# A change to a kernel

A Trainium2 kernel in raw Bass. Each change is traced through the code before it is run; then its result is given, and at the end why.

## The inputs

The reference program's inputs, by name, type and shape:

~~~text
x: float32 [3125, 256]
src: int32 [100000]
dst: int32 [100000]
edge_weight: float32 [100000]
L0_gnn_wq: float32 [256, 256]
L0_gnn_bq: float32 [256]
L0_gnn_wk: float32 [256, 256]
L0_gnn_bk: float32 [256]
L0_gnn_wv: float32 [256, 256]
L0_gnn_bv: float32 [256]
L0_gnn_ws: float32 [256, 256]
L0_gnn_bs: float32 [256]
L0_gnn_we: float32 [1, 1]
L0_gnn_be: float32 [1]
L0_gnn_g1: float32 [256]
L0_gnn_b1: float32 [256]
L0_gnn_g2: float32 [256]
L0_gnn_b2: float32 [256]
L0_gnn_w_ff1: float32 [256, 512]
L0_gnn_b_ff1: float32 [512]
L0_gnn_w_ff2: float32 [512, 256]
L0_gnn_b_ff2: float32 [256]
L0_ffn_router_w: float32 [32, 256]
L0_ffn_router_b: float32 [32]
L0_ffn_W1: float32 [32, 256, 64]
L0_ffn_b1: float32 [32, 64]
L0_ffn_W2: float32 [32, 64, 256]
L0_ffn_b2: float32 [32, 256]
~~~

## The kernel

This version passes the check below. Parts that the changes do not touch are left out, as marked.

~~~python
import concourse.bass as bass
from concourse import mybir
from contextlib import ExitStack
F32 = mybir.dt.float32
F32R = mybir.dt.float32r
BF16 = mybir.dt.bfloat16
I32 = mybir.dt.int32
U32 = mybir.dt.uint32
ALU = mybir.AluOpType
ACT = mybir.ActivationFunctionType
AX = mybir.AxisListType.X
N, D, E = 3125, 256, 100000
FF = 2 * D
NEXP, HID = 32, 64
EPS = 1e-5
RSQRT = float(0x5F3759DF)
NEWTON = 3
P = 128
TILE = 125
NT = N // TILE
KH = D // P
CHUNK = 128
SUB = 1
PC = 8
PP = 98
EROW = PC * CHUNK
NC = PP * PC
SPAN = SUB * CHUNK
PS = PC // SUB
NS = PP * PS
WIN = 5
NW = N // WIN
STEPS = -(-E // SPAN) + NW - 1
GROUP = 2
GC = GROUP * SUB
LOADG = 8
BODY = 2 * LOADG
NG = -(-STEPS // (BODY * GROUP)) * BODY
TURNS = NG // BODY
SLOTS = NG * GROUP
SBLK = SLOTS // P
HI, LO = 24, 131
ROW = HI * LO
MW = WIN * HI
KB = 448
NCOL = 7 * KB
DIST = 5
TABW = 2 * CHUNK + 3 * CHUNK // 2
BIG = 1e30
MAGIC = 12582912.0
SHIFT = 30.0
SCALE = float(D) ** -0.5
MT = (N + NEXP * (P - 1)) // P
ZROWS = -(-MT * P // (2 * TURNS * 12)) * 12
XROW = HID + 1
W_ROW = KH * HID + D + 1
SCH = [(c, KB) for c in range(0, NCOL, KB)]
TRG = [(g, min(4, NT - g)) for g in range(0, NT, 4)]
class Order:
    def __init__(self, eng, sem, per=None):
        self.eng, self.sem, self.per, self.base, self.n = eng, sem, per, 0, 0
    def begin(self, t):
        self.base, self.n = t * self.per, 0
    def end(self):
        assert self.n == self.per, (self.n, self.per)
    def __call__(self, ins, mark=None):
        ins.then_inc(self.sem, 1)
        self.n += 1
        self.eng.wait_ge(self.sem, self.base + self.n)
        if mark is not None:
            self.eng.sem_inc(mark, 1)
def gnn_moe(nc, x, src, dst, edge_weight, wq, bq, wk, bk, wv, bv, ws, bs, we, be, g1, b1, g2, b2,
            w_ff1, b_ff1, w_ff2, b_ff2, router_w, router_b, W1, eb1, W2, eb2, out):
    ctx = ExitStack()
    with ctx:
        def sb(name, shape, dt=F32):
            return ctx.enter_context(nc.sbuf_tensor(name, shape, dt))
        def sem(name):
            return ctx.enter_context(nc.semaphore(name))
        def sem2(name):
            return [sem(name + "0"), sem(name + "1")]
        edge_tab = nc.dram_tensor("edge_tab", [NC, TABW], F32)
        term_rows = nc.dram_tensor("term_rows", [3, SLOTS * SUB, CHUNK], BF16)
        dist_dram = nc.dram_tensor("dist_dram", [DIST, LO], BF16)
        last_lin = nc.dram_tensor("last_lin", [NW], U32)
        adj = nc.dram_tensor("adj", [SLOTS * WIN, ROW], F32)
        xs_dram = nc.dram_tensor("xs_dram", [2 * TURNS * ZROWS, D], F32)
        ys_dram = nc.dram_tensor("ys_dram", [MT * P, D], F32)
        w_dram = nc.dram_tensor("w_dram", [NEXP * P, W_ROW], F32)
        q_dram = nc.dram_tensor("q_dram", [NT, P, KH * TILE], F32)
        ident = sb("ident", [P, P])
        ones = sb("ones", [P, P])
        iota_row = sb("iota_row", [P, LO])
        step_col = sb("step_col", [P, SBLK])
        win_col = sb("win_col", [P, NW // TILE])
        pmod = sb("pmod", [P, 1])
        dist_line = sb("dist_line", [1, DIST, LO], BF16)
        dist_rhs = sb("dist_rhs", [DIST, LO], BF16)
        before = sb("before", [P, P])
        zeros = sb("zeros", [P, D + 1])
        wq_sb = sb("wq_sb", [P, KH, D])
        wk_sb = sb("wk_sb", [P, KH, D])
        wv_sb = sb("wv_sb", [P, KH, D])
        ws_sb = sb("ws_sb", [P, KH, D])
        wf1_sb = sb("wf1_sb", [P, KH, FF])
        wf2_sb = sb("wf2_sb", [P, FF // P, D])
        rw_sb = sb("rw_sb", [P, KH, NEXP])
        bq_col = sb("bq_col", [P, KH])
        bqs_col = sb("bqs_col", [P, KH])
        bk_col = sb("bk_col", [P, KH])
        bf1_col = sb("bf1_col", [P, FF // P])
        rows = {}
        for nm, src_ap, n in (("bv", bv, D), ("bs", bs, D), ("g1", g1, D), ("b1", b1, D), ("g2", g2, D),
                              ("b2", b2, D), ("bf2", b_ff2, D), ("rb", router_b, NEXP), ("be", be, 1),
                              ("we", we.rearrange("a b -> (a b)"), 1)):
            rows[nm] = (sb(nm + "_row", [P, n]), src_ap)
        row = {k: v[0] for k, v in rows.items()}
        with nc.sbuf_tensor("kT", [P, KH, NCOL], F32) as kT, nc.sbuf_tensor("tables", [P, KH * NCOL], F32) as tables:
# ... lines 119 to 123 left out
        V = V_buf[0:TILE, :].rearrange("p (t d) -> p t d", d=D)
        x1 = sb("x1", [TILE, NT, D])
        ARENA = 19260
        arena = sb("arena", [P, ARENA])
        at = [0]
        def view(cols, rows_=P):
            at[0] += cols
            assert at[0] <= ARENA, at[0]
            return arena[0:rows_, at[0] - cols:at[0]]
        step_space = at[0]
        w_e, neg_e = view(EROW, PP), view(EROW + 1, PP)
        F_e, B_e, t_e, dstf = (view(EROW, PP) for _ in range(4))
        di, si = view(EROW, PP).bitcast(I32), view(EROW, PP).bitcast(I32)
        srcf, hi_e, sq_e, sqh_e = F_e, neg_e, w_e, B_e
        edges_only = at[0]
        tab_e = view(PC * TABW, PP).rearrange("p (k c) -> p k c", k=PC)
        codes_o, vals_o = tab_e[:, :, 0:CHUNK], tab_e[:, :, CHUNK:2 * CHUNK]
        terms_o = tab_e[:, :, 2 * CHUNK:TABW].bitcast(BF16).rearrange("p k (c e) -> p k c e", c=3)
        edges_end = at[0]
        gath = arena[:, 0:SBLK * SUB * TABW].rearrange("p (b u c) -> p b u c", b=SBLK, u=SUB)
        assert SBLK * SUB * TABW <= edges_only
        cmp_o = view(NS)
        s_row, o_row, iota_c = view(NS), view(NS), view(NS)
        cmp_s = cmp_o
        diag_flat = view(SBLK * P)
        diag = diag_flat.rearrange("p (b e) -> p b e", b=SBLK)
        s_diag = diag_flat[0:PP, 0:NS]
        e_diag = diag_flat[0:PP, NS:NS + 4 * PP]
        diag_c, diag_e = s_diag.rearrange("p (b e) -> p b e", b=PS), e_diag.rearrange("p (b e) -> p b e", b=4)
        c_row = view(SLOTS)
        code_tab, nval_tab = (tables[:, i * SLOTS * SUB:(i + 1) * SLOTS * SUB] for i in range(2))
        keep_tab = tables[:, 2 * SLOTS * SUB:2 * SLOTS * SUB + SLOTS]
        h = view(2 * D, TILE).rearrange("p (s d) -> p s d", s=2)
        hT, qs = (view(2 * KH * TILE).rearrange("p (s k t) -> p s k t", s=2, k=KH) for _ in range(2))
        at[0] = step_space
        STAGES = 4
        Xs = view(STAGES * GC * MW).rearrange("p (s k m) -> p s k m", s=STAGES, k=GC)
        Ys = view(STAGES * GC * LO).rearrange("p (s k l) -> p s k l", s=STAGES, k=GC)
        stage = view(STAGES * GROUP * LO).rearrange("p (s k l) -> p s k l", s=STAGES, k=GROUP)
        assert at[0] <= SBLK * SUB * TABW
        at[0] = SBLK * SUB * TABW
        HELD = LOADG * GC
        LOADW = LOADG * GC * CHUNK
        dist_rows = view(LOADW)[0:DIST, :].bitcast(BF16).rearrange("p (s c) -> p s c", s=2)
        assert at[0] <= edges_end
        held = view(2 * HELD).rearrange("p (h c) -> p h c", h=2)
        step_end = at[0]
        at[0] = 0
        PT = view(2 * NT * TILE).rearrange("p (s j d) -> p s j d", s=2, j=NT)
        Z = view(2 * NCOL).rearrange("p (s c) -> p s c", s=2)
        A_sb = view(2 * ROW).rearrange("p (s c) -> p s c", s=2)
        assert at[0] - 2 * ROW >= step_end
        at[0] = 0
        def two(*shape):
            n = 2
            for d in shape:
                n *= d
            v = view(n)
            if len(shape) == 1:
                return v.rearrange("p (s c) -> p s c", s=2)
            return v.rearrange("p (s a c) -> p s a c", s=2, a=shape[0])
        gT, x1T, xfT = two(FF // P, TILE), two(KH, TILE), two(KH, TILE)
        x1c, xf = two(D), two(D)
        x_all = view(NT * D, TILE).rearrange("p (t d) -> p t d", d=D)
        xf_all = x_all
        owner = view(MT * NEXP).rearrange("p (j e) -> p j e", e=NEXP)
        RT = NT * NEXP
        k_flat = kT[:, :, :].rearrange("p k c -> p (k c)")
# ... lines 192 to 194 left out
        ES = 8
        xs, ws_e = (V_buf[:, a:a + ES * n].rearrange("p (s c) -> p s c", s=ES) for a, n in ((0, D), (ES * D, W_ROW + 1)))
        xsT, hid, ys = (view(ES * n).rearrange("p (s c) -> p s c", s=ES) for n in (KH * P, P, D))
        best, exp_of, pos = (view(NT, TILE) for _ in range(3))
        pos_i, own_row, oidx = view(NT, TILE).bitcast(U32), view(MT).bitcast(U32), view(ES).bitcast(U32)
        ntile, tincl, tbase, own = view(NEXP), view(NEXP), view(NEXP), view(MT)
        w1s, w2s = ws_e[:, :, 0:KH * HID], ws_e[:, :, KH * HID:W_ROW]
        fcol = sb("fcol", [P, PS])
# ... lines 203 to 217 left out
        def small(cols):
            small_at[0] += cols
            return wk_sb[0:TILE, 0, small_at[0] - cols:small_at[0]]
        st2, st3 = (small(2 * 6).rearrange("p (s c) -> p s c", s=2) for _ in range(2))
        mv2, mv3 = (small(2 * 2).rearrange("p (s c) -> p s c", s=2) for _ in range(2))
# ... lines 223 to 230 left out
        bank = [ctx.enter_context(nc.psum_tensor(f"bank{i}", [P, 512], F32)) for i in range(8)]
        XLOADS = 5
        (pads_set, dst_in, edges_in, scal_in, kv_params_in, params_in, pool_ord, consts_set, dist_in, ws_set,
         ones_set) = (sem(n) for n in (
            "pads_set", "dst_in", "edges_in", "scal_in", "kv_params_in", "params_in", "pool_ord", "consts_set",
            "dist_in", "ws_set", "ones_set"))
        dve_mark, pool_mark = sem("dve_mark"), sem("pool_mark")
        dve_ord, diag_set, rows_bc, dist_set = sem("dve_ord"), sem("diag_set"), sem("rows_bc"), sem("dist_set")
# ... lines 239 to 251 left out
        q_stored = sem2("q_stored")
        rows_in = sem2("rows_in")
        dist_done, x_ready, y_ready, prod_done, sum_ord, sums_ready = (sem(n) for n in (
            "dist_done", "x_ready", "y_ready", "prod_done", "sum_ord", "sums_ready"))
# ... lines 256 to 274 left out
        NWB = NW // TILE
        NCONST = 8
        x_t = x.rearrange("(t p) d -> p t d", p=TILE)
        xs_v, ys_v = (v.ap()[0:MT * P, :].rearrange("(j p) d -> p j d", p=P) for v in (xs_dram, ys_dram))
        out_t = out.rearrange("(t p) d -> p t d", p=TILE)
        adj_v = adj.ap().rearrange("(s d) (h l) -> (d h) s l", d=WIN, l=LO)
        q_v = q_dram.ap().rearrange("t p c -> p t c")
        edge_tab_v = edge_tab.ap().rearrange("(p k) c -> p k c", k=PC)
        def node_tile(v, t):
            return v[:, bass.ds(t, 1), :].rearrange("p t d -> p (t d)")
        R_LAG = 7
        KV_FIRST = 5
        def skewed(eng, front, back, pause=None):
            def pair(i):
                front(2 * i + 1, 1, i)
                back(2 * i, 0, i)
                front(2 * i + 2, 0, i + 1)
                back(2 * i + 1, 1, i)
# ... lines 293 to 306 left out
            def at_time(i, r):
                for step, lag in stages:
                    c = r - lag
                    if not (isinstance(i, int) and not 0 <= per * i + c < n):
                        step(per * i + c, c % per, i + c // per)
# ... lines 312 to 318 left out
        def staged(norm_, front, back):
            def step(t, s, u, v):
                if not (isinstance(t, int) and t + 1 >= NT):
                    front(t + 1, 1 - s, v)
                if not (isinstance(t, int) and t + 2 >= NT):
                    norm_(t + 2, s, u + 1)
                back(t, s, u)
# ... lines 326 to 329 left out
            step(1, 1, 0, 1)
            return step
        def each(eng, step):
            for t in range(3):
                step(t, t % 2, t // 2)
            with eng.Fori(1, NT // 2) as i:
                step(2 * i + 1, 1, i)
                step(2 * i + 2, 0, i + 1)
        def turns(eng, step):
            def turn(i):
                for j in range(BODY):
                    step(i * BODY + j, j, i)
            turn(0)
            with eng.Fori(1, TURNS - 1) as i:
                turn(i)
            turn(TURNS - 1)
        def wait_from(eng, s, value):
            if not (isinstance(value, int) and value <= 0):
                eng.wait_ge(s, value)
        def product_bank(j):
            return bank[j % 2 + 4 * (j % STAGES // 2)]
        def j_bank(first, s):
            return first + s % 2
        first_params, params = [], []
        for w_sb, w in ((wk_sb, wk), (wv_sb, wv), (wq_sb, wq), (ws_sb, ws)):
            first_params.append((w_sb[:, :, :], w.rearrange("(k p) n -> p k n", p=P)))
        for c_sb, v in ((bk_col, bk), (bq_col, bq)):
            first_params.append((c_sb[:, :], v.rearrange("(k p) -> p k", p=P)))
        for w_sb, w in ((wf1_sb, w_ff1), (wf2_sb, w_ff2)):
            params.append((w_sb[:, :, :], w.rearrange("(k p) n -> p k n", p=P)))
        params.append((bf1_col[:, :], b_ff1.rearrange("(k p) -> p k", p=P)))
        for nm in ("bv", "bs", "g1", "b1", "g2", "b2", "bf2", "rb"):
            params.append((rows[nm][0][:, :], rows[nm][1].partition_broadcast(P)))
        for k in range(KH):
            params.append((rw_sb[:, k, :], router_w[:, k * P:(k + 1) * P].rearrange("e p -> p e")))
        w_v = w_dram.ap().rearrange("(e r) c -> e r c", r=P)
        W2_AT = KH * HID
        w_parts = ((w_v[:, :, 0:W2_AT], W1.rearrange("e (p k) h -> e p (k h)", k=KH)),
                   (w_v[:, 0:HID, W2_AT:W2_AT + D], W2), (w_v[:, HID, W2_AT:W2_AT + D], eb2),
                   (w_v[:, 0:HID, W2_AT + D], eb1), (w_v[:, HID, W2_AT + D:W_ROW], eb2[:, 0:1]),
                   (w_v[:, XROW:P, W2_AT:W_ROW].rearrange("e r c -> r e c"),
                    zeros[0:P - XROW, :].unsqueeze(1).to_broadcast([P - XROW, NEXP, D + 1])))
        block = ctx.enter_context(nc.Block())
        @block.sync
        def _(sp):
            for i in range(XLOADS):
                c = slice(i * NT // XLOADS, (i + 1) * NT // XLOADS)
                sp.dma_start(V[:, c, :], x_t[:, c, :]).then_inc(nodes_in[i], 16)
            sp.wait_ge(pads_set, 3)
            whole = E // EROW
            cut = whole // 16 * 16
            for ap, dram, s in ((di, dst, dst_in), (w_e, edge_weight, edges_in), (si, src, edges_in)):
                v = dram[0:whole * EROW].rearrange("(p j) -> p j", j=EROW)
                sp.dma_start(ap[0:cut, 0:EROW], v[0:cut, :]).then_inc(s, 16)
                sp.dma_start(ap[cut:whole, 0:EROW], v[cut:whole, :]).then_inc(s, 16)
                sp.dma_start(ap[whole:whole + 1, 0:E - whole * EROW], dram[whole * EROW:E].unsqueeze(0)).then_inc(s, 16)
            sp.wait_ge(dist_set, 1)
            sp.dma_start(dist_dram.ap().rearrange("c l -> (c l)").unsqueeze(0),
                         dist_line[:, :, :].rearrange("o c l -> o (c l)")).then_inc(dist_in, 16)
            sp.wait_ge(dist_in, 16)
            sp.dma_start(dist_rhs[:, :], dist_dram.ap()).then_inc(dist_in, 16)
            sp.wait_ge(last_set, 1)
            sp.dma_start(last_lin.ap().rearrange("(b p) -> p b", p=TILE), wrow[0:TILE, :],
                         allow_slow_non_contiguous=True).then_inc(last_stored, 16)
            sp.wait_ge(last_stored, 16)
            spread = last_lin.ap().rearrange("(t a) -> a t", a=TILE // WIN)
            for b in range(WIN):
                sp.dma_start(arow0[b:TILE:WIN, :], spread, allow_slow_non_contiguous=True).then_inc(last_in, 16)
            sp.wait_ge(code_set, 1)
            sp.wait_ge(val_set, 1)
            sp.dma_start(edge_tab_v, tab_e[:, :, :]).then_inc(tab_stored, 16)
            for b in range(SBLK):
                sp.wait_ge(gath_in[b // 2], gathered[b // 2])
                for u in range(SUB):
                    sp.dma_start(term_rows.ap().rearrange("c (i u) e -> i c u e", u=SUB)[b * P:(b + 1) * P, :, u, :],
                                 gath[:, b, u, 2 * CHUNK:TABW].bitcast(BF16).rearrange("p (c e) -> p c e", c=3)
                                 ).then_inc(terms_stored, 16)
            def load_rows(n, s):
                sp.dma_start(dist_rows[2:DIST, s, :], term_rows.ap().rearrange("c i e -> c (i e)")[
                    :, bass.ds(n * LOADW, LOADW)]).then_inc(rows_in[s], 16)
            sp.wait_ge(terms_stored, 16 * SUB * SBLK)
            load_rows(0, 0)
            load_rows(1, 1)
            def load_q(t, s, u):
                wait_from(sp, q_split, t - 1)
                sp.dma_start(qT[:, s, :, :].rearrange("p k t -> p (k t)"),
                             q_v[:, bass.ds(t, 1), :].rearrange("p t c -> p (t c)")).then_inc(q_in[s], 16)
            sp.wait_ge(q_stored[0], 16 * (NT // 2 + 1))
            sp.wait_ge(q_stored[1], 16 * (NT // 2))
            for t in range(2):
                load_q(t, t, 0)
            sp.wait_ge(zeros_set, 1)
            def put(g, j, i):
                if j % LOADG == 0:
                    sp.dma_start(xs_dram.ap()[bass.ds((2 * i + j // LOADG) * ZROWS, ZROWS), :],
                                 zeros[0:ZROWS, 0:D]).then_inc(xs_zeroed, 16)
                if j % LOADG == LOADG - 2 and not (isinstance(i, int) and i == TURNS - 1):
                    sp.wait_ge(dist_done, g + 2)
                    load_rows(2 * i + j // LOADG + 2, j // LOADG)
                sp.wait_ge(sums_ready, g + 1)
                sp.dma_start(adj_v[:, bass.ds(g * GROUP, GROUP), :],
                             stage[0:MW, j % STAGES, :, :]).then_inc(stored[j % STAGES], 16)
            turns(sp, put)
# ... lines 433 to 441 left out
            for i in range(XLOADS):
                c = slice(i * NT // XLOADS, (i + 1) * NT // XLOADS)
                sp.dma_start(x_all[:, c, :], x_t[:, c, :]).then_inc(nodes_in[i], 16)
            sp.wait_ge(xs_stored, 16 * NT)
            def load_xs(j, s, u):
                wait_from(sp, xsT_ps, j - ES + 1)
                sp.dma_start(xs[:, s, :], node_tile(xs_v, j)).then_inc(xs_in[s], 16)
            def put_ys(j, s, u):
                sp.wait_ge(ys_set, j + 1)
                sp.dma_start(node_tile(ys_v, j), ys[:, s, :]).then_inc(ys_stored[s], 16)
            pipeline(sp, (load_xs, 0), (put_ys, 6), n=MT, per=ES)
            for i in range(XLOADS):
                c = slice(i * NT // XLOADS, (i + 1) * NT // XLOADS)
                sp.wait_ge(o_set, i + 1)
                sp.dma_start(out_t[:, c, :], x1[:, c, :]).then_inc(out_done, 16)
            sp.wait_ge(out_done, 16 * XLOADS)
        @block.gpsimd
        def _(pool):
            nc.gpsimd.memset(ident[:, :], 0.0).then_inc(pool_ord, 1)
            nc.gpsimd.memset(before[:, :], 1.0).then_inc(pool_ord, 1)
            nc.gpsimd.memset(zeros[:, :], 0.0).then_inc(zeros_set, 1)
            pool.wait_ge(pool_ord, 2)
            nc.gpsimd.affine_select(out=ident[:, :], in_=ident[:, :], compare_op=ALU.not_equal, fill=1.0, base=0,
                                    pattern=[[-1, P]], channel_multiplier=1).then_inc(consts_set, 1)
            nc.gpsimd.memset(ones[:, :], 1.0).then_inc(consts_set, 1)
            nc.gpsimd.iota(iota_c[:, :], [[1, PS], [PS, PP]], base=0, channel_multiplier=0,
                           allow_small_or_imprecise_dtypes=True).then_inc(consts_set, 1)
            nc.gpsimd.iota(iota_row[:, :], [[1, LO]], base=0, channel_multiplier=0,
                           allow_small_or_imprecise_dtypes=True).then_inc(consts_set, 1)
            nc.gpsimd.iota(step_col[:, :], [[P, SBLK]], base=0, channel_multiplier=1,
                           allow_small_or_imprecise_dtypes=True).then_inc(consts_set, 1)
            nc.gpsimd.iota(win_col[:, :], [[TILE, NWB]], base=0, channel_multiplier=1,
                           allow_small_or_imprecise_dtypes=True).then_inc(consts_set, 1)
            nc.gpsimd.memset(kT[:, :, N:NCOL], 0.0).then_inc(consts_set, 1)
            nc.gpsimd.memset(minus_half[:, :], -0.5).then_inc(consts_set, 1)
            pool.wait_ge(kv_params_in, 16 * len(first_params))
            pool.wait_ge(consts_set, NCONST)
            for k in range(KH):
                d = ws_sb[:, k, k * P:(k + 1) * P]
                nc.gpsimd.tensor_tensor(d, d, ident[:, :], ALU.add).then_inc(ws_set, 1)
            nc.gpsimd.affine_select(out=before[:, :], in_=before[:, :], compare_op=ALU.is_gt, fill=0.0, base=0,
                                    pattern=[[1, P]], channel_multiplier=-1).then_inc(ws_set, 1)
            pool.wait_ge(idx_set, 1)
            pool.wait_ge(tab_stored, 16)
            for b in range(SBLK):
                for u in range(SUB):
                    nc.gpsimd.indirect_dma_start(
                        gath[:, b, u, :], None, edge_tab.ap()[:, :],
                        bass.IndirectOffsetOnAxis(ap=cidx[:, u, b:b + 1], axis=0)).then_inc(gath_in[b // 2], 16)
            nc.gpsimd.memset(dist_rows[0:2, :, :], 1.0).then_inc(ones_set, 1)
            pool.wait_ge(arow_set, 1)
            pool.wait_ge(keep_set, 1)
            pool.wait_ge(q_stored[0], 16 * (NT // 2 + 1))
            pool.wait_ge(q_stored[1], 16 * (NT // 2))
            pool.wait_ge(tab_set, SBLK)
            pool.wait_ge(terms_stored, 16 * SUB * SBLK)
            def hold_codes(n, h):
                nc.gpsimd.tensor_copy(held[:, h, :], code_tab[:, bass.ds(n * HELD, HELD)]).then_inc(codes_held, 1)
            hold_codes(0, 0)
            def one_hots(g, j, i):
                h = j // LOADG
                if j % LOADG == 0:
                    pool.wait_ge(codes_held, 2 * i + h + 1)
                if j % LOADG == 2 and not (isinstance(i, int) and i == TURNS - 1 and h):
                    wait_from(pool, x_ready, g - 2)
                    hold_codes(2 * i + h + 1, 1 - h)
                wait_from(pool, prod_done, g - STAGES + 1)
                pool.sem_inc(pool_mark, 1)
                for k in range(GC):
                    c = j % LOADG * GC + k
                    ins = nc.gpsimd.tensor_scalar(Xs[:, j % STAGES, k, :], iota_row[:, 0:MW], held[:, h, c:c + 1], None,
                                                  ALU.is_equal)
                ins.then_inc(x_ready, 1)
# ... lines 515 to 519 left out
            def fetch(t, s, u):
                if isinstance(t, int) and t == 2:
                    for q in range(STAGES):
                        pool.wait_ge(stored[q], 16 * (NG // STAGES))
                wait_from(pool, p_ready, t - 1)
                nc.gpsimd.tensor_copy(gidx[0:TILE, s:s + 1], arow[0:TILE, bass.ds(t, 1)]).then_inc(gidx_set, 1)
                pool.wait_ge(gidx_set, t + 1)
                pool.sem_inc(pool_mark, 1)
                nc.gpsimd.indirect_dma_start(
                    A_sb[0:TILE, s, :], None, adj.ap()[0:early_rows if isinstance(t, int) and t < 2 else SLOTS * WIN, :],
                    bass.IndirectOffsetOnAxis(ap=gidx[0:TILE, s:s + 1], axis=0)).then_inc(a_in[s], 16)
            each(pool, fetch)
            def ffn_offset(t, s, u):
                pool.wait_ge(x1c_set, t + 1)
                pool.sem_inc(pool_mark, 1)
                nc.gpsimd.tensor_tensor(node_tile(x1, t), node_tile(x1, t), row["bf2"][0:TILE, :], ALU.add).then_inc(x1b_set, 1)
            def norm_offset(t, s, u):
                if isinstance(t, int) and t == 0:
                    for i in range(XLOADS):
                        pool.wait_ge(nodes_in[i], 32)
                nc.gpsimd.tensor_tensor(node_tile(x_all, t), node_tile(x_all, t), row["b2"][0:TILE, :], ALU.add).then_inc(xb_set, 1)
            def inverse_spread(rs, mv, s, done, t):
                nc.gpsimd.tensor_scalar_add(rs[:, s:s + 1], mv[:, s, 1:2], EPS).then_inc(done, 1)
                pool.wait_ge(done, 2 * t + 1)
                pool.sem_inc(pool_mark, 1)
                nc.gpsimd.tensor_tensor(rs[:, s:s + 1], rs[:, s:s + 1], minus_half[:, :], ALU.pow).then_inc(done, 1)
            def spread_2(t, s, u):
                pool.wait_ge(mv2_set, t + 1)
                pool.sem_inc(pool_mark, 1)
                inverse_spread(rs2, mv2, s, rs2_set, t)
            def spread_3(t, s, u):
                pool.wait_ge(mv3_set, t + 1)
                pool.sem_inc(pool_mark, 1)
                inverse_spread(rs3, mv3, s, rs3_set, t)
# ... lines 554 to 557 left out
            for t in range(NT):
                nc.gpsimd.indirect_dma_start(xs_dram.ap()[:, :], bass.IndirectOffsetOnAxis(ap=pos_i[:, t:t + 1], axis=0),
                                             xf_all[:, t, :], None).then_inc(xs_stored, 16)
            pool.wait_ge(w_made, 16 * len(w_parts))
            pool.wait_ge(own_set, 1)
            def weights(j, s, u):
                wait_from(pool, o_ps, j - ES + 1)
                nc.gpsimd.tensor_copy(oidx[:, s:s + 1], own_row[:, bass.ds(j, 1)]).then_inc(oidx_set, 1)
                pool.wait_ge(oidx_set, j + 1)
                pool.sem_inc(pool_mark, 1)
                nc.gpsimd.indirect_dma_start(ws_e[:, s, 0:W_ROW], None, w_dram.ap()[:, :],
                                             bass.IndirectOffsetOnAxis(ap=oidx[:, s:s + 1], axis=0)).then_inc(w_in[s], 16)
            pipeline(pool, (weights, 0), n=MT, per=ES)
            for s in range(ES):
                pool.wait_ge(ys_stored[s], 16 * (MT // ES))
            for i in range(XLOADS):
                for t in range(i * NT // XLOADS, (i + 1) * NT // XLOADS):
                    nc.gpsimd.indirect_dma_start(xf_all[:, t, :], None, ys_dram.ap()[:, :],
                                                 bass.IndirectOffsetOnAxis(ap=pos_i[:, t:t + 1], axis=0)).then_inc(gath_in[i], 16)
        @block.scalar
        def _(act):
# ... lines 579 to 588 left out
            def n_norm(t, s, u):
                wait_from(act, hT_ps, t - 1)
                nc.scalar.activation(h[:, s, :], node_tile(V, t), ACT.Identity, bias=nmr[:, bass.ds(t, 1)],
                                     scale=rstd[:, bass.ds(t, 1)]).then_inc(h_ready, 1)
            def n_front(t, s, u):
                act.wait_ge(hT_ps, t + 1)
                wait_from(act, vs_ps, t - 1)
                nc.scalar.copy(hT[:, s, :, :], bank[2 + s][:, 0:KH * TILE].rearrange("p (k t) -> p k t", k=KH)).then_inc(hT_ready, 1)
            def n_back(t, s, u):
                act.wait_ge(kq_ps, t + 1)
                for m in range(KH):
                    ins = nc.scalar.activation(kT[:, m, bass.ds(t * TILE, TILE)],
                                               bank[4 + s][:, m * TILE:(m + 1) * TILE], ACT.Identity, bias=bk_col[:, m:m + 1])
                ins.then_inc(k_ready, 1)
# ... lines 603 to 612 left out
                act.wait_ge(q_ready, t + 2)
                act.dma_start(q_v[:, bass.ds(t, 1), :].rearrange("p t c -> p (t c)"),
                              qs[:, s, :, :].rearrange("p k t -> p (k t)")).then_inc(q_stored[s], 16)
            step = staged(n_norm, n_front, n_back)
            def turn_of_nodes(i):
                step(2 * i, 0, i, i)
                step(2 * i + 1, 1, i, i + 1)
# ... lines 620 to 628 left out
            for b in range(SBLK):
                act.wait_ge(tabT_done, b + 1)
                ps = bank[6 + b % 2][:, 0:2 * SUB * P].rearrange("p (c u i) -> p c i u", c=2, u=SUB)
                def steps(tab):
                    return tab[:, b * SUB * P:(b + 1) * SUB * P].rearrange("p (i u) -> p i u", u=SUB)
                nc.scalar.copy(steps(code_tab), ps[:, 0, :, :])
                nc.scalar.mul(steps(nval_tab), ps[:, 1, :, :], -1.0).then_inc(tab_set, 1)
            def query_parts(t, s, u):
                act.wait_ge(q_in[s], 16 * (u + 1))
                wait_from(act, s_ready, len(SCH) * (t - 1))
                nc.scalar.copy(q_hi[:, s, :, :], qT[:, s, :, :]).then_inc(q_hi_set, 1)
            for t in range(2):
                query_parts(t, t, 0)
            act.wait_ge(terms_stored, 16 * SUB * SBLK)
            def columns(g, j, i):
                s, q = j % 2, j % STAGES
                act.wait_ge(dist_done, g + 1)
                wait_from(act, prod_done, g - STAGES + 1)
                for k in range(GC):
                    i = g * GC + k
                    ins = nc.scalar.activation(Ys[:, q, k, :], bank[2 + s][:, k * LO:(k + 1) * LO], ACT.Relu,
                                               scale=nval_tab[:, bass.ds(i, 1)])
                ins.then_inc(y_ready, 1)
            turns(act, columns)
            def exps(t, s, b):
                c, n = SCH[b]
                ins = nc.scalar.activation(Z[0:TILE, s, c:c + n], Z[0:TILE, s, c:c + n], ACT.Exp, bias=nmax[:, s:s + 1])
                if b == len(SCH) - 1:
                    ins.then_inc(e_ready, 1)
            def key_parts(b):
                c, n = SCH[b]
                nc.scalar.copy(k_hi[:, :, c:c + n], kT[:, :, c:c + n]).then_inc(k_hi_set, 1)
            def weights(t, s, t_next, u):
                if not (isinstance(t, int) and t + 2 >= NT):
                    query_parts(t + 2, s, u + 1)
                wait_from(act, attn_done, t - 1)
                for g, (j, n) in enumerate(TRG):
                    act.wait_ge(tr_ready, len(TRG) * t + g + 1)
                    nc.scalar.copy(PT[0:TILE, s, j:j + n, :], bank[4 + g % 2][0:TILE, 0:n * TILE].rearrange(
# ... lines 668 to 690 left out
            def f_pick(t, s, u):
                act.wait_ge(x1n_set, t + 1)
                wait_from(act, x1T_ps, t - 1)
                nc.scalar.copy(x1c[0:TILE, s, :], node_tile(x1, t)).then_inc(x1c_set, 1)
            def f_copy(t, s, u):
                act.wait_ge(x1T_ps, t + 1)
                wait_from(act, f1_ps, t - 1)
                nc.scalar.copy(x1T[:, s, :, :], bank[s][:, 0:KH * TILE].rearrange("p (k t) -> p k t", k=KH)).then_inc(x1T_set, 1)
            def f_gelu(t, s, u):
                act.wait_ge(f1_ps, t + 1)
                wait_from(act, f2_ps, t - 1)
                for m in range(FF // P):
                    ins = nc.scalar.activation(gT[:, s, m, :], bank[2 + s][:, m * TILE:(m + 1) * TILE], ACT.Gelu_apprx_tanh,
                                               bias=bf1_col[:, m:m + 1])
                ins.then_inc(g_set, 1)
            def r_pick(t, s, u):
                act.wait_ge(xf_set, t + 1)
                wait_from(act, xfT_ps, t - 1)
                nc.scalar.copy(xf[0:TILE, s, :], node_tile(xf_all, t)).then_inc(xfc_set, 1)
            def r_copy(t, s, u):
                act.wait_ge(xfT_ps, t + 1)
                wait_from(act, lg_ps, t - 1)
                nc.scalar.copy(xfT[:, s, :, :], bank[6 + s][:, 0:KH * TILE].rearrange("p (k t) -> p k t", k=KH)).then_inc(xfT_set, 1)
            pipeline(act, (f_pick, 0), (r_copy, R_LAG + 1), (f_gelu, 1), (f_copy, 0), (r_pick, R_LAG))
            act.wait_ge(ones_row, 1)
            def e_copy(j, s, u):
                act.wait_ge(xsT_ps, j + 1)
                wait_from(act, hid_ps, j - ES + 1)
                nc.scalar.copy(xsT[:, s, :], bank[j_bank(0, s)][:, 0:KH * P]).then_inc(xsT_set, 1)
            def e_relu(j, s, u):
                act.wait_ge(hid_ps, j + 1)
                wait_from(act, o_ps, j - ES + 1)
                nc.scalar.activation(hid[0:HID, s, :], bank[j_bank(2, s)][0:HID, 0:P], ACT.Relu,
                                     bias=w2s[0:HID, s, D:D + 1]).then_inc(hid_set, 1)
            pipeline(act, (e_relu, 2), (e_copy, 0), n=MT, per=ES)
        @block.vector
        def _(dve):
            V_ = nc.vector
# ... lines 729 to 733 left out
            def rounded(ap, in_ap, mul, add):
                od(V_.tensor_scalar(ap, in_ap, mul, add, ALU.mult, ALU.add))
                od(V_.tensor_scalar_add(ap, ap, MAGIC))
                od(V_.tensor_scalar_add(ap, ap, -MAGIC))
# ... lines 738 to 754 left out
            def st_tile(st, t):
                return st[:, bass.ds(t, 1), :].rearrange("p t c -> p (t c)")
# ... lines 757 to 773 left out
            od(V_.tensor_copy(dist_line[:, 2, :], i1))
            V_.memset(dist_line[:, 3:DIST, :], 1.0).then_inc(dist_set, 1)
            dve.wait_ge(dst_in, 16 * 3)
            od(V_.tensor_copy(fcol[0:PP, :], di[:, 0:EROW:SPAN]))
# ... lines 778 to 863 left out
            def query_rest(t, s, u):
                dve.wait_ge(q_hi_set, t + 1)
                V_.tensor_tensor(q_lo[:, s, :, :], qT[:, s, :, :], q_hi[:, s, :, :].bitcast(F32), ALU.subtract).then_inc(q_split, 1)
# ... lines 867 to 890 left out
            def key_rest(b):
                c, n = SCH[b]
                dve.wait_ge(k_hi_set, b + 1)
                V_.tensor_tensor(k_lo[:, :, c:c + n], kT[:, :, c:c + n], k_hi[:, :, c:c + n].bitcast(F32),
                                 ALU.subtract).then_inc(k_split, 1)
            def exclude(t, s, u):
                dve.wait_ge(a_in[s], 16 * (u + 1))
                wait_from(dve, tr_ready, len(TRG) * (t - 1))
                V_.tensor_scalar(Z[0:TILE, s, :], A_sb[0:TILE, s, 0:NCOL], 0.0, -BIG, ALU.is_equal, ALU.mult).then_inc(excluded, 1)
# ... lines 900 to 912 left out
            def weigh(t, s, u):
                dve.wait_ge(e_ready, t + 1)
                V_.tensor_tensor_reduce(out=Z[0:TILE, s, :], in0=Z[0:TILE, s, :], in1=A_sb[0:TILE, s, 0:NCOL], scale=1.0,
                                        scalar=0.0, op0=ALU.mult, op1=ALU.add, accum_out=den[:, s:s + 1]).then_inc(p_ready, 1)
# ... lines 917 to 933 left out
            def early_statistics(t, s, u):
                if isinstance(t, int) and t == NT - 1:
                    statistics(st1, 0, NT - 2)
            def later_query_rest(t, s, u):
                if not (isinstance(t, int) and t < 2):
                    query_rest(t, s, u)
# ... lines 940 to 942 left out
            def x1_scale(t, s, u):
                v = node_tile(x1, t)
                if isinstance(t, int) and t == 3:
                    statistics(st1, NT - 2, NT)
                V_.scalar_tensor_tensor(v, v, mean[:, bass.ds(t, 1)], row["g1"][0:TILE, :], ALU.subtract, ALU.mult).then_inc(
                    x1s_set, 1)
            def x1_offset(t, s, u):
                v = node_tile(x1, t)
                dve.wait_ge(x1s_set, t + 1)
                V_.scalar_tensor_tensor(v, v, rstd[:, bass.ds(t, 1)], row["b1"][0:TILE, :], ALU.mult, ALU.add).then_inc(x1n_set, 1)
            def y2_sum(t, s, u):
                dve.wait_ge(f2_ps, t + 1)
                dve.wait_ge(x1b_set, t + 1)
                V_.tensor_tensor(node_tile(x1, t), bank[4 + s][0:TILE, 0:D], node_tile(x1, t), ALU.add).then_inc(y2_used, 1)
            def y2_stats(t, s, u):
                dve.wait_ge(y2_used, t + 1)
                dve.sem_inc(dve_mark, 1)
                V_.bn_stats(st2[:, s, :], node_tile(x1, t)).then_inc(st2_set, 1)
            def y2_var(t, s, u):
                dve.wait_ge(st2_set, t + 1)
                dve.sem_inc(dve_mark, 1)
                V_.bn_aggr(mv2[:, s, :], st2[:, s, :]).then_inc(mv2_set, 1)
            def x2_scale(t, s, u):
                v = node_tile(x1, t)
                dve.wait_ge(rs2_set, 2 * t + 2)
                V_.scalar_tensor_tensor(v, v, mv2[:, s, 0:1], row["g2"][0:TILE, :], ALU.subtract, ALU.mult).then_inc(x2s_set, 1)
            def x2_sum(t, s, u):
                v = node_tile(x1, t)
                dve.wait_ge(x2s_set, t + 1)
                dve.wait_ge(xb_set, t + 1)
                V_.scalar_tensor_tensor(v, v, rs2[:, s:s + 1], node_tile(x_all, t), ALU.mult, ALU.add).then_inc(x2_set, 1)
            def x2_stats(t, s, u):
                dve.wait_ge(x2_set, t + 1)
                dve.sem_inc(dve_mark, 1)
                V_.bn_stats(st3[:, s, :], node_tile(x1, t)).then_inc(st3_set, 1)
            def x2_var(t, s, u):
                dve.wait_ge(st3_set, t + 1)
                wait_from(dve, xf_set, t - 1)
                dve.sem_inc(dve_mark, 1)
                V_.bn_aggr(mv3[:, s, :], st3[:, s, :]).then_inc(mv3_set, 1)
            def r_norm(t, s, u):
                dve.wait_ge(rs3_set, 2 * t + 2)
                V_.tensor_scalar(node_tile(xf_all, t), node_tile(x1, t), mv3[:, s, 0:1], rs3[:, s:s + 1],
                                 ALU.subtract, ALU.mult).then_inc(xf_set, 1)
            def r_logits(t, s, u):
                dve.wait_ge(lg_ps, t + 1)
                V_.tensor_tensor(node_tile(by_tile(lg), t)[0:TILE, :], bank[6 + s][0:TILE, D:D + NEXP], row["rb"][0:TILE, :],
                                 ALU.add).then_inc(lg_set, 1)
# ... lines 991 to 995 left out
            def over_experts(ap):
                return ap[:, :].unsqueeze(2).to_broadcast([TILE, NT, NEXP])
            FAR = 1024.0
# ... lines 999 to 1030 left out
            def e_out(j, s, u):
                dve.wait_ge(o_ps, j + 1)
                wait_from(dve, ys_stored[s], 16 * u)
                V_.tensor_scalar_max(ys[:, s, :], bank[j_bank(4, s)][:, 0:D], 0.0).then_inc(ys_set, 1)
            pipeline(dve, (e_out, 0), n=MT, per=ES)
            for i in range(XLOADS):
                c = slice(i * NT // XLOADS, (i + 1) * NT // XLOADS)
                dve.wait_ge(gath_in[i], gathered[i] + 16 * (NT // XLOADS))
                V_.tensor_tensor(x1[:, c, :], x1[:, c, :], xf_all[:, c, :], ALU.add).then_inc(o_set, 1)
        @block.tensor
        def _(pe):
            mm = nc.tensor.matmul
            tr = nc.tensor.transpose
            pe.wait_ge(consts_set, NCONST)
            def transposed(src_ap, ps):
                for k in range(KH):
                    ins = tr(ps[:, k * TILE:(k + 1) * TILE], src_ap[:, k * P:(k + 1) * P], ident[0:TILE, 0:TILE])
                return ins
            pe.wait_ge(kv_params_in, 16 * len(first_params))
            pe.wait_ge(ws_set, KH)
            def n_front(t, s, u):
                pe.wait_ge(h_ready, t + 1)
                wait_from(pe, hT_ready, t - 1)
                transposed(h[:, s, :], bank[2 + s]).then_inc(hT_ps, 1)
            def n_back(t, s, u):
                pe.wait_ge(hT_ready, t + 1)
                wait_from(pe, q_ready, t)
                for w, w_sb in enumerate((wk_sb, wq_sb)):
                    for m in range(KH):
                        for k in range(KH):
                            ins = mm(bank[4 + s][:, (KH * w + m) * TILE:(KH * w + m + 1) * TILE], w_sb[:, k, m * P:(m + 1) * P],
                                     hT[:, s, k, :], start=(k == 0), stop=(k == KH - 1))
                ins.then_inc(kq_ps, 1)
                wait_from(pe, vs_ready, t - 1)
                for k in range(KH):
                    mm(bank[6 + s][0:TILE, 0:D], hT[:, s, k, :], wv_sb[:, k, :], start=(k == 0), stop=(k == KH - 1))
                for k in range(KH):
                    ins = mm(bank[6 + s][0:TILE, D:2 * D], hT[:, s, k, :], ws_sb[:, k, :], start=(k == 0), stop=(k == KH - 1))
                ins.then_inc(vs_ps, 1)
            def spread():
                pe.wait_ge(diag_set, 1)
                mm(bank[0][:, 0:512], ones[0:PP, :], s_diag[:, 0:512], start=True, stop=True)
                mm(bank[1][:, 0:NS - 512], ones[0:PP, :], s_diag[:, 512:NS], start=True, stop=True).then_inc(rows_bc, 1)
                pe.wait_ge(diag_set, 2)
                pe.wait_ge(s_copied, 1)
                mm(bank[1][:, 0:4 * PP], ones[0:PP, :], e_diag, start=True, stop=True).then_inc(rows_bc, 1)
            skewed(pe, n_front, n_back, pause=spread)
            pe.wait_ge(hT_ready, NT)
            pe.wait_ge(q_ready, NT + 1)
            pe.wait_ge(vs_ready, NT)
            pe.wait_ge(diag_set, 3)
            for q in range(0, SBLK, 4):
                n = min(4, SBLK - q)
                ins = mm(bank[3 + q // 4][:, 0:n * P], ones[:, :], diag[:, q:q + n, :], start=True, stop=True)
            ins.then_inc(rows_bc, 1)
            for b in range(SBLK):
                pe.wait_ge(rel_set, b + 1)
                if b >= 2:
                    pe.wait_ge(tab_set, b - 1)
                for c in range(2):
                    for u in range(SUB):
                        q = c * SUB + u
                        ins = tr(bank[6 + b % 2][:, q * P:(q + 1) * P], gath[:, b, u, c * P:(c + 1) * P], ident[:, :])
                ins.then_inc(tabT_done, 1)
            pe.wait_ge(dist_in, 32)
            pe.wait_ge(ones_set, 1)
            pe.wait_ge(keep_set, 1)
            pe.wait_ge(tab_set, SBLK)
            def distances(g, s, j, loads):
                if j % LOADG == 0:
                    pe.wait_ge(rows_in[j // LOADG], 16 * loads)
                for k in range(GC):
                    c = ((j % LOADG) * GC + k) * CHUNK
                    ins = mm(bank[2 + s][:, k * LO:(k + 1) * LO], dist_rows[:, j // LOADG, c:c + CHUNK], dist_rhs[:, :],
                             start=True, stop=True)
                ins.then_inc(dist_done, 1)
            distances(0, 0, 0, 1)
            distances(1, 1, 1, 1)
            def product(g, j, i):
                s = j % 2
                pe.wait_ge(y_ready, g + 1)
                if not (isinstance(i, int) and i == TURNS - 1 and j >= BODY - 2):
                    distances(g + 2, s, (j + 2) % BODY, i + 1 + (j + 2) // BODY)
                pe.wait_ge(x_ready, g + 1)
                wait_from(pe, sums_ready, g - STAGES + 1)
                wait_from(pe, sums_ready, g - STAGES + 1)
                for k in range(GC):
                    o = product_bank(j)[0:MW, k // SUB * LO:(k // SUB + 1) * LO]
                    ins = mm(o, Xs[:, j % STAGES, k, :], Ys[:, j % STAGES, k, :], start=(k % SUB == 0), stop=(k % SUB == SUB - 1))
                ins.then_inc(prod_done, 1)
            turns(pe, product)
            pe.wait_ge(sums_ready, NG)
            pe.wait_ge(k_ready, NT)
            def front(t, s, u):
                pe.wait_ge(q_split, t + 1)
                for b, (c, n) in enumerate(SCH):
                    ahead = len(SCH) - 4
                    wait_from(pe, s_used, len(SCH) * t + (b - 3 if b >= 4 else min(b + 1 - ahead, 0)))
                    if isinstance(t, int) and t == 0:
                        pe.wait_ge(k_split, b + 1)
                    parts = [(q, v, k) for k in range(KH) for q, v in ((q_hi, k_hi), (q_hi, k_lo), (q_lo, k_hi))]
                    for i, (q, v, k) in enumerate(parts):
                        ins = mm(bank[b % 4][0:TILE, 0:n], q[:, s, k, :], v[:, k, c:c + n],
                                 start=(i == 0), stop=(i == len(parts) - 1))
                    ins.then_inc(s_ready, 1)
            def back(t, s, u):
                wait_from(pe, o_used, t - 1)
                pe.wait_ge(p_ready, t + 1)
                def weigh(g):
                    j0, n = TRG[g]
                    pe.wait_ge(pt_ready, len(TRG) * t + g + 1)
                    for j in range(j0, j0 + n):
                        ins = mm(bank[6 + s][0:TILE, 0:D], PT[0:TILE, s, j, :], V[:, j, :], start=(j == 0), stop=(j == NT - 1))
                    return ins
                for g, (j0, n) in enumerate(TRG):
                    wait_from(pe, pt_ready, len(TRG) * t + (g - 1 if g >= 2 else 0))
# ... lines 1147 to 1158 left out
            def f_tr(t, s, u):
                pe.wait_ge(x1c_set, t + 1)
                wait_from(pe, x1T_set, t - 1)
                transposed(x1c[0:TILE, s, :], bank[s]).then_inc(x1T_ps, 1)
            def f_1(t, s, u):
                pe.wait_ge(x1T_set, t + 1)
                wait_from(pe, g_set, t - 1)
                for m in range(FF // P):
                    for k in range(KH):
                        ins = mm(bank[2 + s][:, m * TILE:(m + 1) * TILE], wf1_sb[:, k, m * P:(m + 1) * P], x1T[:, s, k, :],
                                 start=(k == 0), stop=(k == KH - 1))
                ins.then_inc(f1_ps, 1)
            def f_2(t, s, u):
                pe.wait_ge(g_set, t + 1)
                wait_from(pe, y2_used, t - 1)
                for m in range(FF // P):
                    ins = mm(bank[4 + s][0:TILE, 0:D], gT[:, s, m, :], wf2_sb[:, m, :], start=(m == 0), stop=(m == FF // P - 1))
                ins.then_inc(f2_ps, 1)
            def r_tr(t, s, u):
                pe.wait_ge(xfc_set, t + 1)
                wait_from(pe, lg_set, t - 1)
                transposed(xf[0:TILE, s, :], bank[6 + s]).then_inc(xfT_ps, 1)
            def r_logits(t, s, u):
                pe.wait_ge(xfT_set, t + 1)
                for k in range(KH):
                    ins = mm(bank[6 + s][0:TILE, D:D + NEXP], xfT[:, s, k, :], rw_sb[:, k, :], start=(k == 0), stop=(k == KH - 1))
                ins.then_inc(lg_ps, 1)
            pipeline(pe, (f_1, 1), (r_logits, R_LAG + 1), (f_tr, 0), (f_2, 2), (r_tr, R_LAG))
            pe.wait_ge(y2_used, NT)
            pe.wait_ge(hot_set, 1)
            pe.wait_ge(ws_set, KH + 1)
            half = (NT + 1) // 2 * NEXP
            for q, c in enumerate((slice(0, half), slice(half, NT * NEXP))):
# ... lines 1192 to 1196 left out
            def e_tr(j, s, u):
                pe.wait_ge(xs_in[s], 16 * (u + 1))
                wait_from(pe, xsT_set, j - 1)
                for k in range(KH):
                    ins = tr(bank[j_bank(0, s)][:, k * P:(k + 1) * P], xs[:, s, k:D:KH], ident[:, :])
                ins.then_inc(xsT_ps, 1)
            def e_1(j, s, u):
                pe.wait_ge(xsT_set, j + 1)
                pe.wait_ge(w_in[s], 16 * (u + 1))
                wait_from(pe, hid_set, j - 1)
                for k in range(KH):
                    ins = mm(bank[j_bank(2, s)][0:HID, 0:P], w1s[:, s, k * HID:(k + 1) * HID], xsT[:, s, k * P:(k + 1) * P],
                             start=(k == 0), stop=(k == KH - 1))
                ins.then_inc(hid_ps, 1)
            def e_2(j, s, u):
                pe.wait_ge(hid_set, j + 1)
                wait_from(pe, ys_set, j - 1)
                mm(bank[j_bank(4, s)][:, 0:D], hid[0:XROW, s, :], w2s[0:XROW, s, 0:D], start=True, stop=True).then_inc(o_ps, 1)
            pipeline(pe, (e_1, 2), (e_tr, 0), (e_2, 3), n=MT, per=ES)
    return nc
_INS = ['x', 'src', 'dst', 'edge_weight', 'L0_gnn_wq', 'L0_gnn_bq', 'L0_gnn_wk', 'L0_gnn_bk', 'L0_gnn_wv', 'L0_gnn_bv',
# ... lines 1218 to 1220 left out
def kernel(**inputs):
# ... lines 1222 to 1227 left out
    for name in _INS:
        a = _np.ascontiguousarray(inputs[name])
        arrays[f"in_{name}"] = a
        args.append(nc.dram_tensor(f"in_{name}", a.shape, _mybir.dt.from_np(a.dtype), kind="ExternalInput").ap())
    out = nc.dram_tensor("out_0", (3125, 256), _mybir.dt.float32, kind="ExternalOutput").ap()
# ... lines 1233 to 1236 left out
~~~

## The check

Each version is built for the chip and then run in the instruction-level simulator with its race detector on. The run must end, and the outputs must be finite and agree with the reference within bounds. A version can fail by a data race, a semaphore race, a deadlock, NaN or inf, wrong values, a read of memory that it has not written, or a refusal by the build. The simulator fills memory that was never written with NaN and refuses most reads of bytes that still belong to an earlier tile.

## Change 1, to the kernel above

~~~diff
--- before.py
+++ after.py
@@ -45,6 +45,7 @@
 KB = 448
 NCOL = 7 * KB
 DIST = 5
+STRIP = 32
 TABW = 2 * CHUNK + 3 * CHUNK // 2
 BIG = 1e30
 MAGIC = 12582912.0
@@ -95,7 +96,7 @@
         win_col = sb("win_col", [P, NW // TILE])
         pmod = sb("pmod", [P, 1])
         dist_line = sb("dist_line", [1, DIST, LO], BF16)
-        dist_rhs = sb("dist_rhs", [DIST, LO], BF16)
+        dist_rhs = sb("dist_rhs", [(GC - 1) * STRIP + DIST, LO], BF16)
         before = sb("before", [P, P])
         zeros = sb("zeros", [P, D + 1])
         wq_sb = sb("wq_sb", [P, KH, D])
@@ -163,8 +164,8 @@
         assert at[0] <= SBLK * SUB * TABW
         at[0] = SBLK * SUB * TABW
         HELD = LOADG * GC
-        LOADW = LOADG * GC * CHUNK
-        dist_rows = view(LOADW)[0:DIST, :].bitcast(BF16).rearrange("p (s c) -> p s c", s=2)
+        LOADW = LOADG * CHUNK
+        dist_rows = view(LOADW)[0:(GC - 1) * STRIP + DIST, :].bitcast(BF16).rearrange("p (s c) -> p s c", s=2)
         assert at[0] <= edges_end
         held = view(2 * HELD).rearrange("p (h c) -> p h c", h=2)
         step_end = at[0]
@@ -348,6 +349,8 @@
                 eng.wait_ge(s, value)
         def product_bank(j):
             return bank[j % 2 + 4 * (j % STAGES // 2)]
+        def dist_bank(s, k):
+            return bank[2 + s + 4 * k]
         def j_bank(first, s):
             return first + s % 2
         first_params, params = [], []
@@ -387,7 +390,8 @@
             sp.dma_start(dist_dram.ap().rearrange("c l -> (c l)").unsqueeze(0),
                          dist_line[:, :, :].rearrange("o c l -> o (c l)")).then_inc(dist_in, 16)
             sp.wait_ge(dist_in, 16)
-            sp.dma_start(dist_rhs[:, :], dist_dram.ap()).then_inc(dist_in, 16)
+            for k in range(GC):
+                sp.dma_start(dist_rhs[k * STRIP:k * STRIP + DIST, :], dist_dram.ap()).then_inc(dist_in, 16)
             sp.wait_ge(last_set, 1)
             sp.dma_start(last_lin.ap().rearrange("(b p) -> p b", p=TILE), wrow[0:TILE, :],
                          allow_slow_non_contiguous=True).then_inc(last_stored, 16)
@@ -405,8 +409,10 @@
                                  gath[:, b, u, 2 * CHUNK:TABW].bitcast(BF16).rearrange("p (c e) -> p c e", c=3)
                                  ).then_inc(terms_stored, 16)
             def load_rows(n, s):
-                sp.dma_start(dist_rows[2:DIST, s, :], term_rows.ap().rearrange("c i e -> c (i e)")[
-                    :, bass.ds(n * LOADW, LOADW)]).then_inc(rows_in[s], 16)
+                for k in range(GC):
+                    sp.dma_start(dist_rows[k * STRIP + 2:k * STRIP + DIST, s, :].rearrange("c (i e) -> c i e", e=CHUNK),
+                                 term_rows.ap().rearrange("c (i k) e -> c k i e", k=GC)[
+                                     :, k, bass.ds(n * LOADG, LOADG), :]).then_inc(rows_in[s], 16)
             sp.wait_ge(terms_stored, 16 * SUB * SBLK)
             load_rows(0, 0)
             load_rows(1, 1)
@@ -488,11 +494,16 @@
                     nc.gpsimd.indirect_dma_start(
                         gath[:, b, u, :], None, edge_tab.ap()[:, :],
                         bass.IndirectOffsetOnAxis(ap=cidx[:, u, b:b + 1], axis=0)).then_inc(gath_in[b // 2], 16)
-            nc.gpsimd.memset(dist_rows[0:2, :, :], 1.0).then_inc(ones_set, 1)
+            pool.wait_ge(ws_set, KH + 1)
+            for k in range(GC):
+                if k:
+                    pool.wait_ge(ones_set, k)
+                nc.gpsimd.memset(dist_rows[k * STRIP:k * STRIP + 2, :, :], 1.0).then_inc(ones_set, 1)
             pool.wait_ge(arow_set, 1)
             pool.wait_ge(keep_set, 1)
             pool.wait_ge(q_stored[0], 16 * (NT // 2 + 1))
             pool.wait_ge(q_stored[1], 16 * (NT // 2))
+            pool.wait_ge(ones_set, GC)
             pool.wait_ge(tab_set, SBLK)
             pool.wait_ge(terms_stored, 16 * SUB * SBLK)
             def hold_codes(n, h):
@@ -646,7 +657,7 @@
                 wait_from(act, prod_done, g - STAGES + 1)
                 for k in range(GC):
                     i = g * GC + k
-                    ins = nc.scalar.activation(Ys[:, q, k, :], bank[2 + s][:, k * LO:(k + 1) * LO], ACT.Relu,
+                    ins = nc.scalar.activation(Ys[:, q, k, :], dist_bank(s, k)[:, 0:LO], ACT.Relu,
                                                scale=nval_tab[:, bass.ds(i, 1)])
                 ins.then_inc(y_ready, 1)
             turns(act, columns)
@@ -1092,16 +1103,17 @@
                         q = c * SUB + u
                         ins = tr(bank[6 + b % 2][:, q * P:(q + 1) * P], gath[:, b, u, c * P:(c + 1) * P], ident[:, :])
                 ins.then_inc(tabT_done, 1)
-            pe.wait_ge(dist_in, 32)
-            pe.wait_ge(ones_set, 1)
+            pe.wait_ge(dist_in, 16 * (1 + GC))
+            pe.wait_ge(ones_set, GC)
             pe.wait_ge(keep_set, 1)
             pe.wait_ge(tab_set, SBLK)
             def distances(g, s, j, loads):
                 if j % LOADG == 0:
-                    pe.wait_ge(rows_in[j // LOADG], 16 * loads)
+                    pe.wait_ge(rows_in[j // LOADG], 16 * GC * loads)
+                c = j % LOADG * CHUNK
                 for k in range(GC):
-                    c = ((j % LOADG) * GC + k) * CHUNK
-                    ins = mm(bank[2 + s][:, k * LO:(k + 1) * LO], dist_rows[:, j // LOADG, c:c + CHUNK], dist_rhs[:, :],
+                    rows_ = slice(k * STRIP, k * STRIP + DIST)
+                    ins = mm(dist_bank(s, k)[:, 0:LO], dist_rows[rows_, j // LOADG, c:c + CHUNK], dist_rhs[rows_, :],
                              start=True, stop=True)
                 ins.then_inc(dist_done, 1)
             distances(0, 0, 0, 1)
~~~

### Trace

1. The diff, in order.
- `STRIP = 32` is a new constant.
- `dist_rhs` grows from 5 to (2-1)*32+5 = 37 partitions, at the same bytes per partition.
- `LOADW` drops from 8*2*128 = 2048 to 8*128 = 1024. `dist_rows` becomes 37 partitions by 1024 fp32 columns, which is two slots of 1024 bf16. `held` and `step_end` move down.
- `dist_bank(s, k)` is `bank[2 + s + 4 * k]`.
- SP: the `dist_rhs` load becomes two DMAs on `dist_in`, and `load_rows` becomes two DMAs on `rows_in[s]`.
- Pool: waits on `ws_set`, two memsets with waits on `ones_set`, and a later wait on `ones_set`.
- ACT: `columns` reads `dist_bank(s, k)[:, 0:LO]`.
- PE: new counts on `dist_in`, `ones_set` and `rows_in`; the distance matmul takes partition strips and two banks.

2. Sizes. GC = 2. STEPS = 782+624 = 1406, NG = 44*16 = 704, TURNS = 44, SLOTS = 1408, SBLK = 11, TABW = 448. The arena cursor is set to 11*448 = 4928. `dist_rows` takes 4928..5952 (formerly ..6976), `held` takes 5952..5984 (formerly 6976..7008), and `step_end` is 5984. `edges_end` is 8193+3584 = 11777, so `assert at[0] <= edges_end` holds. A_sb starts at 2*3125+2*3136 = 12522, which is at least 5984. `dist_rhs` gains partitions only, so space does not grow.

3. Which older tiles lie under the moved views? w_e 0..1024, neg_e ..2049, F_e ..3073, B_e ..4097, t_e ..5121, dstf ..6145, di ..7169. The new `dist_rows` covers the tail of t_e and part of dstf, and `held` now falls in dstf. Could DVE still be reading dstf? The old memset of `dist_rows[0:2]` ran over all of 4928..6976, hence over all of dstf on partitions 0 and 1, behind `pool.wait_ge(tab_stored, 16)`. The edge tiles are declared as whole-tile views over PP = 98 partitions, so partitions 32 and 33 belong to the same tiles. The table is stored only after `code_set` and `val_set`; `held` is written later still, after `tab_set` at 11. DVE's own edge lines are partly left out, but the column range written is a subset of the old one. `gath` stops at 4928, so the gathers do not touch either view.

4. The first later tenant of 4928..5984: PT slot 1 spans 3125..6250. The first PT copy follows `tr_ready`, and PE reaches attention after `pe.wait_ge(sums_ready, NG)`. Those sums imply every product and one-hot, so every `held` and `dist_rows` read is over. Xs, Ys and stage end at 960+1048+1048 = 3056. No overlap.

5. `dist_rhs`: SP waits `dist_in` at 16 with only the first DMA issued, then issues two. The total is 48, and PE waits `16 * (1 + GC)` = 48. Both DMAs must be complete for that value, so an intermediate count cannot satisfy it. Rows 0..4 and 32..36 receive the five rows of dist_dram. Rows 5..31 are never written; are they read? `rows_ = slice(k * STRIP, k * STRIP + DIST)` gives 0:5 and 32:37 only. Closed.

6. The ones rows: memset of partitions 0:2, then `wait_ge(ones_set, 1)`, then 32:34. Total 2; PE waits GC = 2. `ws_set` reaches KH+1 = 3 from two adds and one affine_select earlier on the same queue, so that wait can be met. Neither wait depends on anything behind it. Rows 2..4 and 34..36 come from DMA, disjoint from the memset rows. A bf16 fill in SBUF starting at partition 0 or 32 has legal placement.

7. `load_rows` indices. The source view `c (i k) e -> c k i e` maps step row 2*i+k. Load n, strip k takes groups 8n..8n+7: shape [3, 8, 128]. The destination `[k*32+2 : k*32+5, s, :]` split as (i e) is also [3, 8, 128]. First trip n = 0: strip 1 receives steps 1, 3, ..., 15. Middle n = 40: groups 320..327. Last n = 87: groups 696..703, ending exactly at NG = 704. Partitions move only in dim 0 on the SBUF side, and each contiguous run is 256 bytes.

8. Does matmul pick the same step? Group g = 16i+j uses slot j//8, column (j%8)*128, strip k: step 2g+k. ACT scales with `nval_tab` at `g * GC + k`, and the pool one-hot uses held column (j%8)*2+k. All three name step 2g+k.

9. `rows_in` counts: each load adds 32, and PE waits `16 * GC * loads`. Slot 0, first: 32. At j = 14, `distances(g + 2, s, 0, i + 2)` waits 32*(i+2). At j = 6, `(j + 2) % BODY` = 8 and the wait is 32*(i+1) on slot 1. Final loads: slot 1 in turn 43 waits 32*44, and 44 loads fill it. Can a newer load's increments stand in for an older one's? SP issues the next load of slot 0 at j = 6 after `dist_done >= 16i+8`, so PE has already passed the full wait and finished groups 16i..16i+7. At j = 14 the same holds for slot 1 with 16i+16. So no two loads of one slot are in flight, and overwriting unread rows is excluded too. SP's final-turn guard skips both; in turn 42 it issues n = 86 and 87, the last needed.

10. PSUM. Products use banks 0, 1, 4, 5. Distances use 2/6 for even groups and 3/7 for odd. Banks 6 and 7 formerly idle here; who used them last? The table transposes `bank[6 + b % 2]`, copied out by ACT up to `tab_set` 11, and PE waits `pe.wait_ge(tab_set, SBLK)` before the first distance. Earlier, the `bank[6 + s]` values are covered by `vs_ready` at NT. The third rows_bc matmuls touch banks 3, 4, 5 and are behind `keep_set`, as far as printed lines show.

11. During the turns, PE writes g+2 into bank pair s only after `y_ready >= g+1`; that increment is on ACT's second activation, and the ScalarE queue is FIFO, so both banks have been read. ACT waits `dist_done >= g+1`, on the k = 1 matmul. Do the two strips finish out of order? The Trainium skill's TensorE page says MATMULs complete in program order, even across row tiles, so the increment covers k = 0.

12. Row tiles in one bank are a hazard in the PSUM page. Strip 0 writes bank 2+s and strip 32 writes bank 6+s, so concurrent row tiles never share one. The next full-array product writes 0, 1, 4 or 5. After the turns, attention writes banks 0..7 behind `sums_ready` NG, which implies all y reads. DVE's `sums` is left out; the printed product banks it must read are unchanged.

13. Operand legality: both matmul operands start at 0 or at 32, K = 5 fits in a 32-row strip, M = 128, N = 131 fp32 = 524 bytes in one bank, bf16 in and fp32 out. The TensorE page allows row positions 0/32/64/96 and ties them to the operands' start partitions; lhsT and rhs agree in both strips. ACT reads 131 columns at column 0, all written by that matmul.

14. Weighing: no fault stands in the printed lines. The riskiest new access is the distance matmul into banks 6 and 7 from partitions 32..36; it is closed by `pe.wait_ge(tab_set, SBLK)`, `ones_set` at GC, `dist_in` at 48 and the separate banks for the strips. What remains is a builder restriction on row-strip matmuls or an unseen DVE use. The forecast is a pass.

Verdict before the run: it passes the check (chance of passing: 86 in 100).

### Result

The version passed the check.

## Why change 1 passed

A near version failed with a data race:

~~~text
RaceCondition: Serialization hazard (Pool instruction with Q7 core 2 writing SBUF partitions 32-47 then Pool instruction with Q7 core 0 writing SBUF partitions 32-47): the earlier instruction is Pool instruction #19 and engine Pool is only synchronized with Pool instructions through #18 when the current instruction issues; two Q7 cores both reading, or both writing, the same 16 SBUF partitions at the same time can corrupt data and hang the Pool engine (seen on trn2 hardware). Make the Pool engine wait for the earlier instruction's completion before it issues the current one.
Earlier instruction:
[cut]
~~~

From that version to this one:

~~~diff
--- before.py
+++ after.py
@@ -495,5 +495,8 @@
                         gath[:, b, u, :], None, edge_tab.ap()[:, :],
                         bass.IndirectOffsetOnAxis(ap=cidx[:, u, b:b + 1], axis=0)).then_inc(gath_in[b // 2], 16)
+            pool.wait_ge(ws_set, KH + 1)
             for k in range(GC):
+                if k:
+                    pool.wait_ge(ones_set, k)
                 nc.gpsimd.memset(dist_rows[k * STRIP:k * STRIP + 2, :, :], 1.0).then_inc(ones_set, 1)
             pool.wait_ge(arow_set, 1)
@@ -501,4 +504,5 @@
             pool.wait_ge(q_stored[0], 16 * (NT // 2 + 1))
             pool.wait_ge(q_stored[1], 16 * (NT // 2))
+            pool.wait_ge(ones_set, GC)
             pool.wait_ge(tab_set, SBLK)
             pool.wait_ge(terms_stored, 16 * SUB * SBLK)
~~~

The riskiest point is the ones fill at partition 32: `nc.gpsimd.memset(dist_rows[k * STRIP:k * STRIP + 2, :, :], 1.0)`. The old fill started at partition 0. With k = 1 it starts at 32, and because Pool counts its cores from the operand's start, core 0 writes partitions 32 and 33. A full-height Pool instruction starting at 0 serves 32-47 with core 2.

The rule comes from the message: two Q7 cores must not both write the same 16 partitions at once, so Pool must wait for the earlier instruction. The Trainium skill's GPSIMD page adds that consecutive Pool instructions are not a barrier between cores.

The near version failed exactly so: core 2 (#19), then core 0, on 32-47. The message does not name #19; likely it is the `affine_select` of `before`, the last full-height Pool compute instruction before the fills. `pool.wait_ge(ws_set, KH + 1)` counts two adds plus that select, so it closes the pair.

The mirror case is `hold_codes`, whose full-height copy puts core 2 on 32-47 after the second fill; `pool.wait_ge(ones_set, GC)` orders it. Dropping only that wait is not run. The wait between the fills separates core 0 from core 0, so the message shows no need for it.

The trace in hindsight. The pass was reached without its riskiest point. Step 6 checked the new Pool waits only for deadlock and legal placement, and never asked which Q7 cores write partitions 32-47; step 14 then ranked the matmul into banks 6 and 7 highest. Recounted and correct: 1406 steps, 704 groups, 44 turns, arena columns 4928 to 5984, `dist_in` at 48, and 32 per load on `rows_in`. Step 3 leaned on left-out DVE edge lines, step 10 on unseen lines behind `keep_set`, and step 12 on the left-out `sums`. The result settles, for the simulator, the doubts about a builder refusal of the row strips and about unseen DVE use. Timing on a chip is not run.

To carry over. When a Pool compute instruction is given a start partition other than 0, recount which Q7 core serves each 16 partitions. Then look for a completion wait or an explicit drain between it and each Pool instruction before and after it in which a different core also writes, or also reads, the same 16 partitions.
